# Attention phase: three-bank rotation for the score and exp tiles, per-tile exps, and a new order of projection steps and stack loads

A Trainium2 kernel in raw Bass, reviewed for correctness before it was run.

## The reference

~~~python
import numpy as np
import jax
import jax.numpy as jnp
def _softmax(x, axis=-1):
    return jax.nn.softmax(x, axis=axis)
def _gelu(x):
    return jax.nn.gelu(x, approximate=True)
def _silu(x):
    return jax.nn.silu(x)
def _sigmoid(x):
    return jax.nn.sigmoid(x)
def _layernorm(x, axis=-1, eps=1e-05):
    m = jnp.mean(x, axis=axis, keepdims=True)
    v = jnp.var(x, axis=axis, keepdims=True)
    return (x - m) / jnp.sqrt(v + eps)
def _scatter_add(tgt, idx, src, axis=0):
    return tgt.at[idx].add(src)
def _segment_sum(src, seg, n):
    return jax.ops.segment_sum(src, seg, n)
kernel_name = 'mk_adaln_d1_jaxref_r8_867e32'
def setup_inputs(seed: int=0):
    np.random.seed(seed)
    _w = jnp.asarray
    def _L0_attn_setup():
        import jax, jax.numpy as jnp
        import numpy as np
        import math
        D_MODEL = 128
        NUM_HEADS = 16
        D_K = D_MODEL // NUM_HEADS
        B, S = (2, 256)
        def _linear_weight(key, out_f, in_f):
            return jax.random.normal(key, (out_f, in_f), jnp.float32) * math.sqrt(2.0 / in_f)
        key = jax.random.key(seed)
        ks = jax.random.split(key, 5)
        x = jax.random.normal(ks[0], (B, S, D_MODEL), jnp.float32)
        return {'x': x, 'Wq': _linear_weight(ks[1], D_MODEL, D_MODEL), 'bq': jnp.zeros((D_MODEL,), jnp.float32), 'Wk': _linear_weight(ks[2], D_MODEL, D_MODEL), 'bk': jnp.zeros((D_MODEL,), jnp.float32), 'Wv': _linear_weight(ks[3], D_MODEL, D_MODEL), 'bv': jnp.zeros((D_MODEL,), jnp.float32), 'Wo': _linear_weight(ks[4], D_MODEL, D_MODEL), 'bo': jnp.zeros((D_MODEL,), jnp.float32)}
    _L0_attn_in = _L0_attn_setup()
    def _L0_ffn_setup():
        import jax, jax.numpy as jnp
        import numpy as np
        B, T, E = (2, 256, 128)
        NEXP, TOPK, INTER = (8, 2, 176)
        key = jax.random.key(seed)
        ks = jax.random.split(key, 5)
        s = 0.02
        return {'x': jax.random.normal(ks[0], (B, T, E), dtype=jnp.float32), 'gate_w': jax.random.normal(ks[1], (NEXP, E), dtype=jnp.float32) * s, 'wg': jax.random.normal(ks[2], (NEXP, INTER, E), dtype=jnp.float32) * s, 'wu': jax.random.normal(ks[3], (NEXP, INTER, E), dtype=jnp.float32) * s, 'wd': jax.random.normal(ks[4], (NEXP, E, INTER), dtype=jnp.float32) * s}
    _L0_ffn_in = _L0_ffn_setup()
    _L0_c = _w((lambda *s: np.random.randn(*s).astype(np.float32) * 0.05)(16, 128))
    _L0_wmod = _w((lambda *s: np.random.randn(*s).astype(np.float32) * 0.05)(128, 6 * 128) * 128 ** (-0.5))
    _d = {'L0_attn_x': _L0_attn_in['x'], 'L0_attn_Wq': _L0_attn_in['Wq'], 'L0_attn_bq': _L0_attn_in['bq'], 'L0_attn_Wk': _L0_attn_in['Wk'], 'L0_attn_bk': _L0_attn_in['bk'], 'L0_attn_Wv': _L0_attn_in['Wv'], 'L0_attn_bv': _L0_attn_in['bv'], 'L0_attn_Wo': _L0_attn_in['Wo'], 'L0_attn_bo': _L0_attn_in['bo'], 'L0_ffn_gate_w': _L0_ffn_in['gate_w'], 'L0_ffn_wg': _L0_ffn_in['wg'], 'L0_ffn_wu': _L0_ffn_in['wu'], 'L0_ffn_wd': _L0_ffn_in['wd'], 'L0_c': _L0_c, 'L0_wmod': _L0_wmod}
    _x0 = _d['L0_attn_x']
    _d['L0_attn_x'] = jax.random.normal(jax.random.fold_in(jax.random.key(seed), 1), (16, 512, 128), dtype=_x0.dtype)
    del _x0
    return _d
def reference(L0_attn_x, L0_attn_Wq, L0_attn_bq, L0_attn_Wk, L0_attn_bk, L0_attn_Wv, L0_attn_bv, L0_attn_Wo, L0_attn_bo, L0_ffn_gate_w, L0_ffn_wg, L0_ffn_wu, L0_ffn_wd, L0_c, L0_wmod):
    def _L0_attn_ref(x, Wq, bq, Wk, bk, Wv, bv, Wo, bo):
        import jax, jax.numpy as jnp
        import numpy as np
        import math
        D_MODEL = 128
        NUM_HEADS = 16
        D_K = D_MODEL // NUM_HEADS
        B, S = (2, 256)
        def _linear_weight(key, out_f, in_f):
            return jax.random.normal(key, (out_f, in_f), jnp.float32) * math.sqrt(2.0 / in_f)
        b, s, _ = x.shape
        q = jnp.einsum('bsd,ed->bse', x, Wq) + bq
        k = jnp.einsum('bsd,ed->bse', x, Wk) + bk
        v = jnp.einsum('bsd,ed->bse', x, Wv) + bv
        q = q.reshape(b, s, NUM_HEADS, D_K).transpose(0, 2, 1, 3)
        k = k.reshape(b, s, NUM_HEADS, D_K).transpose(0, 2, 1, 3)
        v = v.reshape(b, s, NUM_HEADS, D_K).transpose(0, 2, 1, 3)
        scores = jnp.einsum('bhqd,bhkd->bhqk', q, k) / math.sqrt(D_K)
        attn = jax.nn.softmax(scores, axis=-1)
        out = jnp.einsum('bhqk,bhkd->bhqd', attn, v)
        out = out.transpose(0, 2, 1, 3).reshape(b, s, D_MODEL)
        return jnp.einsum('bsd,ed->bse', out, Wo) + bo
    def _L0_ffn_ref(x, gate_w, wg, wu, wd):
        import jax, jax.numpy as jnp
        import numpy as np
        B, T, E = (2, 256, 128)
        NEXP, TOPK, INTER = (8, 2, 176)
        scores = jnp.einsum('btd,ed->bte', x, gate_w)
        topk_scores, topk_idx = jax.lax.top_k(scores, TOPK)
        topk_probs = jax.nn.softmax(topk_scores, axis=-1)
        onehot = jax.nn.one_hot(topk_idx, NEXP, dtype=x.dtype)
        gating = jnp.sum(onehot * topk_probs[..., None], axis=-2)
        g = jnp.einsum('btd,eid->btei', x, wg)
        u = jnp.einsum('btd,eid->btei', x, wu)
        h = jax.nn.silu(g) * u
        expert_out = jnp.einsum('btei,edi->bted', h, wd)
        y = jnp.sum(gating[..., None] * expert_out, axis=-2)
        return y
    x = L0_attn_x
    mod = (_silu(L0_c) @ L0_wmod).reshape(L0_c.shape[0], 6, 1, -1)
    sa, ca, ga, sb, cb, gb = (mod[:, 0], mod[:, 1], mod[:, 2], mod[:, 3], mod[:, 4], mod[:, 5])
    ga = (2 * (ga >= 0) - 1) * jnp.maximum(jnp.abs(ga), 0.25)
    gb = (2 * (gb >= 0) - 1) * jnp.maximum(jnp.abs(gb), 0.25)
    h = _layernorm(x, axis=-1) * (1 + ca) + sa
    x = x + ga * _L0_attn_ref(h, L0_attn_Wq, L0_attn_bq, L0_attn_Wk, L0_attn_bk, L0_attn_Wv, L0_attn_bv, L0_attn_Wo, L0_attn_bo)
    h = _layernorm(x, axis=-1) * (1 + cb) + sb
    x = x + gb * _L0_ffn_ref(h, L0_ffn_gate_w, L0_ffn_wg, L0_ffn_wu, L0_ffn_wd)
    return x
_drawn_inputs = setup_inputs
def setup_inputs(seed=0):
    import zlib
    import numpy as np
    out = dict(_drawn_inputs(seed))
    spreads = {'L0_attn_bq': (0.0, 0.687),
     'L0_attn_bk': (0.0, 0.8),
     'L0_attn_bv': (0.0, 0.1),
     'L0_attn_bo': (0.0, 0.327)}
    factors = {'L0_ffn_gate_w': 8.0, 'L0_ffn_wg': 8.0, 'L0_ffn_wu': 8.0, 'L0_ffn_wd': 8.0}
    for name, (base, spread) in spreads.items():
        noise = np.random.default_rng([zlib.crc32(name.encode()), seed]).standard_normal(out[name].shape)
        drawn = base * np.exp(spread * noise) if base else spread * noise
        out[name] = jnp.asarray(drawn.astype(out[name].dtype))
    for name, factor in factors.items():
        out[name] = (out[name] * factor).astype(out[name].dtype)
    return out
~~~

## The kernel before

This version passed the check below.

Parts that the change does not touch are left out, as marked.

~~~python
import math
from contextlib import ExitStack
import concourse.bass as bass
import numpy as np
from concourse import mybir
F32 = mybir.dt.float32
BF16 = mybir.dt.bfloat16
ALU = mybir.AluOpType
ACT = mybir.ActivationFunctionType
AX = mybir.AxisListType
P = 128
NB, S, D = 16, 512, 128
NH, DK = 16, 8
NE, INTER = 8, 176
QT = S // P
NT = NB * QT
HID = NE * INTER
NC = HID // P
EPS = 1e-5
SCALE = 1.0 / math.sqrt(DK)
PAIRS = NH // 2
GROUP = 4
NG = NH // GROUP
NS = NB * NG
TERMS = 6
SIDE = 64
SHIFT = TERMS * DK
VW = 32
STACK_DMAS = 18
PRM = 16
RSTD, NMR, CA, SA, GA, GABO, CB, SB, GB = 0, 4, 8, 9, 10, 11, 12, 13, 14
ST_BANK, S_BANK, PV_BANK, MISC_BANK = 0, 4, 6, 7
ROUTE_STEPS = 21
def lin(f, n, d):
    if d is None:
        return f(n)
    assert f(n + 4) - f(n + 2) == f(n + 2) - f(n)
    return d * (f(n + 2) - f(n)) + f(n)
def wait(eng, sem, f, n, d):
    v = lin(f, n, d)
    if not isinstance(v, int) or v > 0:
        eng.wait_ge(sem, v)
def batch_of(n, d):
    return n if d is None else d * 2 + n
def misc_at(b, k):
    g, r = divmod(k, GROUP)
    s = NG * b + g
    if r == 0:
        step = ("shift", s + 1, NS)
    elif r == 1:
        step = ("o", s - 2, NS)
    else:
        step = {2: ("k", b + 1, NB), 3: ("v", b + 1, NB), 7: ("oT", b - 1, NB), 10: ("y", b - 1, NB),
                11: ("x1", b - 1, NB), 14: ("hT", b + 2, NB), 15: ("q", b + 2, NB)}.get(k)
    return step[:2] if step and 0 <= step[1] < step[2] else None
def misc_order():
    steps = [("hT", 0), ("q", 0)]
    for b in range(-1, NB + 1):
        steps += [misc_at(b, k) for k in range(NH) if misc_at(b, k)]
    return {step: i for i, step in enumerate(steps)}
def misc2_at(n, c):
    step = {3: ("h", n + 1), 4: ("route", n + 1), 6: ("out", n - 1), 8: ("gates", n + 1)}.get(c)
    return step if step and 0 <= step[1] < NB else None
def misc2_order():
    steps = []
    for n in range(-1, NB + 1):
        steps += [misc2_at(n, c) for c in range(NC) if misc2_at(n, c)]
    return {step: i for i, step in enumerate(steps)}
def adaln_block(nc, x, Wq, bq, Wk, bk, Wv, bv, Wo, bo, gate_w, wg, wu, wd, c, wmod,
                ident_c, rows_c, rank_c, out):
    with ExitStack() as ctx:
        def sb(name, shape, dt=F32):
            return ctx.enter_context(nc.sbuf_tensor(name, shape, dt))
        def sem(name):
            return ctx.enter_context(nc.semaphore(name))
        q_parts_d = nc.dram_tensor("q_parts_d", [NB, 3, P, S], BF16, kind="Internal").ap()
        k_parts_d = nc.dram_tensor("k_parts_d", [NB, 3, P, S], BF16, kind="Internal").ap()
        prm_d = nc.dram_tensor("prm_d", [NB, P, PRM], F32, kind="Internal").ap()
        prm2_d = nc.dram_tensor("prm2_d", [NB, P, PRM], F32, kind="Internal").ap()
        x1_d = nc.dram_tensor("x1_d", [NB, S, D], F32, kind="Internal").ap()
        mv_d = nc.dram_tensor("mv_d", [NB, P, QT * 2], F32, kind="Internal").ap()
# ... lines 82 to 145 left out
        ps = ctx.enter_context(nc.psum_tensor("ps", [P, 8, S], F32))
# ... lines 147 to 210 left out
        N_CONSTS = 14
        SETUP_W, SETUP_GC, SETUP_MOD, SETUP_FFN = 0, 1, 2, 3
        FFN_GROUPS = [(w, c0, min(4, NC - c0)) for w in range(3) for c0 in range(0, NC, 4)]
        N_SETUP = SETUP_FFN + len(FFN_GROUPS)
        FIRST, LOOP = 2, (NB - 4) // 2
        block = ctx.enter_context(nc.Block())
        @block.sync
        def _(sp):
# ... lines 219 to 252 left out
            for i in range(2):
                for side in range(2):
                    spare = slice(SIDE * side + SHIFT + 2, SIDE * (side + 1))
                    for st in (q_st[i][side], k_st[i]):
                        sp.dma_start(st[spare, :, :], q_st[i][1 - side][spare, :, :]).then_inc(zeros_stacked, 16)
            def load_x_a(n, d):
                wait(sp, misc_drained, lambda n: at["hT", n - 1] + 1 if n else 0, n, d)
                b = batch_of(n, d)
                sp.dma_start(x_a[:, :, :], x[b].rearrange("(t p) d -> p t d", p=P)).then_inc(xa_loaded, 16)
                sp.dma_start(prm_a[:, :], prm_d[b]).then_inc(xa_loaded, 16)
            def load_x_r(n, d):
                wait(sp, misc_drained, lambda n: at["x1", n - 1] + 1 if n else 0, n, d)
                b = batch_of(n, d)
                sp.dma_start(x_r[:, :, :], x[b].rearrange("(t p) d -> p t d", p=P)).then_inc(xr_loaded, 16)
                sp.dma_start(prm_t[:, :], prm_d[b]).then_inc(xr_loaded, 16)
            def stack_shift(b, g, d):
                wait(sp, misc_drained, lambda b: at["shift", NG * b + g] + 1, b, d)
                for side in range(2):
                    for part in range(2):
                        row = SIDE * side + SHIFT + part
                        src = 2 * QT * (2 * side + part)
                        sp.dma_start(q_st[b % 2][side][row:row + 1, 2 * g:2 * g + 2, :],
                                     shift_t[g % 2][src:src + 2 * QT, :]).then_inc(shift_stacked, 16)
            def store_parts(n, d):
                b = batch_of(n, d)
                for i, (parts, dram) in enumerate(((q_parts, q_parts_d), (k_parts, k_parts_d))):
                    wait(sp, split_ready, lambda n: 2 * n + i + 1, n, d)
                    sp.dma_start(dram[b].rearrange("t r s -> r t s"), parts[:, :, :]).then_inc(parts_stored, 16)
            def load_stacks(n, d):
                b = batch_of(n, d)
                wait(sp, parts_stored, lambda n: 32 * (n + 1), n, d)
                if d is None and n <= 1:
                    sp.wait_ge(ones_stacked, 64)
                    sp.wait_ge(zeros_stacked, 128)
                for side in range(2):
                    lo, hi = SIDE * side, SIDE * (side + 1)
                    sp.dma_start(q_st[n % 2][side][lo + SHIFT:lo + SHIFT + 2, :, :],
                                 q_st[n % 2][1 - side][lo + SHIFT:lo + SHIFT + 2, :, :]).then_inc(stack_ready, 16)
                    for u in range(TERMS // 2):
                        dst = slice(lo + 2 * DK * u, lo + 2 * DK * (u + 1))
                        for st, dram, parts in ((q_st[n % 2][side], q_parts_d, ((0, 0), (1, 1), (0, 2))[u]),
                                                (k_st[n % 2], k_parts_d, ((1, 2), (1, 2), (0, 1))[u])):
                            first, second = parts
                            if first == second:
                                for t in range(2):
                                    sp.dma_start(st[lo + DK * (2 * u + t):lo + DK * (2 * u + t + 1), :, :],
                                                 dram[b, first, lo:hi, :].rearrange("(e j) s -> e j s", e=DK)
                                                 ).then_inc(stack_ready, 16)
                            else:
                                src = dram[b, first:second + 1:second - first, lo:hi, :]
                                sp.dma_start(st[dst, :, :].rearrange("p j s -> p (j s)"),
                                             src.rearrange("t (e j) s -> t e (j s)", e=DK)).then_inc(stack_ready, 16)
            def store_x1(n, d):
                wait(sp, stats_ready, lambda n: n + 1, n, d)
                b = batch_of(n, d)
                sp.dma_start(x1_d[b].rearrange("(t p) d -> p t d", p=P), x1_s[:, :, :]).then_inc(x1_stored, 16)
                sp.dma_start(mv_d[b], mv_b[:, :, :]).then_inc(x1_stored, 16)
            def batch(b, d=None):
                if b + 2 < NB:
                    load_x_a(b + 2, d)
                if 0 <= b < NB:
                    stack_shift(b, 1, d)
                if 0 <= b - 1:
                    load_x_r(b - 1, d)
                if b + 1 < NB:
                    store_parts(b + 1, d)
                if 0 <= b < NB:
                    stack_shift(b, 2, d)
                if b + 1 < NB:
                    load_stacks(b + 1, d)
                if 0 <= b < NB:
                    stack_shift(b, 3, d)
                if 0 <= b - 1:
                    store_x1(b - 1, d)
                if b + 1 < NB:
                    stack_shift(b + 1, 0, d)
            load_x_a(0, None)
            for b in range(-1, FIRST):
                batch(b)
            with sp.Fori(0, LOOP) as d:
                batch(FIRST, d)
                batch(FIRST + 1, d)
            for b in range(FIRST + 2 * LOOP, NB + 1):
                batch(b)
            sp.wait_ge(x1_stored, 32 * NB)
            sp.dma_start(mv[:, :, :].rearrange("p (b t) k -> p b (t k)", b=NB), mv_d.rearrange("b p k -> p b k")
                         ).then_inc(mv_loaded, 16)
            sp.wait_ge(prm2_ready, 1)
            sp.dma_start(prm2_d.rearrange("b p k -> p b k"), prm[:, :, :]).then_inc(prm2_stored, 16)
            sp.wait_ge(prm2_stored, 16)
            def load_x_b(n, d):
                wait(sp, misc2_drained, lambda n: at2["h", n - 1] + 1 if n else 0, n, d)
                b = batch_of(n, d)
                sp.dma_start(x_a[:, :, :], x1_d[b].rearrange("(t p) d -> p t d", p=P)).then_inc(xb_loaded, 16)
                sp.dma_start(prm_a[:, :], prm2_d[b]).then_inc(xb_loaded, 16)
            def load_x_z(n, d):
                wait(sp, misc2_drained, lambda n: at2["out", n - 1] + 1 if n else 0, n, d)
                b = batch_of(n, d)
                sp.dma_start(x_r[:, :, :], x1_d[b].rearrange("(t p) d -> p t d", p=P)).then_inc(z_loaded, 16)
                sp.dma_start(prm_t[:, :], prm2_d[b]).then_inc(z_loaded, 16)
            def store_out(n, d):
                wait(sp, misc2_drained, lambda n: at2["out", n] + 1, n, d)
                sp.dma_start(out[batch_of(n, d)].rearrange("(t p) d -> p t d", p=P), out_s[:, :, :]
                             ).then_inc(out_stored, 16)
            def ffn_block(n, d=None):
                if 0 <= n + 2 < NB:
                    load_x_b(n + 2, d)
# ... lines 360 to 373 left out
        def _(pe):
# ... lines 375 to 380 left out
            for i in range(4):
                mm = pe.transpose(bank[:, P * i:P * (i + 1)], w_nat[:, i, :], ident[:, :])
            mm.then_inc(setup_filled, 1)
            bank = setup_bank(SETUP_GC)
            pe.transpose(bank[:, 0:NE], gw_nat[:, :], ident[0:NE, 0:NE])
            pe.wait_ge(c_ready, 2)
            pe.transpose(bank[:, NE:NE + NB], c_silu[:, :], ident[0:NB, 0:NB])
            pe.transpose(bank[:, 32:36], b_nat[:, :], ident[0:4, 0:4])
            pe.transpose(bank[:, 36:38], b_perm[:, :], ident[0:2, 0:2]).then_inc(setup_filled, 1)
            bank = setup_bank(SETUP_MOD)
            pe.wait_ge(setup_drained, SETUP_GC + 1)
            for i in range(6):
                mm = pe.matmul(bank[:, NB * i:NB * (i + 1)], wmod_s[:, D * i:D * (i + 1)], c_t[:, :],
                               start=True, stop=True)
            mm.then_inc(setup_filled, 1)
            pe.wait_ge(ffn_loaded, 48)
            for i, (w, c0, n) in enumerate(FFN_GROUPS):
                bank = setup_bank(SETUP_FFN + i)
                for m in range(n):
                    mm = pe.transpose(bank[:, P * m:P * (m + 1)], ffn_nat[:, w, P * (c0 + m):P * (c0 + m + 1)],
                                      ident[:, :])
                mm.then_inc(setup_filled, 1)
            pe.wait_ge(setup_drained, N_SETUP)
            pe.wait_ge(fills_done, 6)
            def misc_step(kind, n, g, d):
                key = (lambda n: (kind, NG * n + g)) if kind in ("shift", "o") else (lambda n: (kind, n))
                wait(pe, misc_drained, lambda n: at[key(n)], n, d)
# ... lines 408 to 415 left out
                elif kind == "v":
                    for t in range(QT):
                        mm = pe.matmul(misc[:, P * t:P * (t + 1)], h_t[:, P * t:P * (t + 1)], wvT,
                                       start=True, stop=True)
                elif kind == "shift":
                    wait(pe, shift_ready, lambda n: NG * n + g + 1, n, d)
                    mm = pe.transpose(misc_bf[0:8 * QT, 0:P],
                                      shift[g % 2][:, :, :, :, :].rearrange("p a b c q -> p (a b c q)"), identb[:, :])
                elif kind == "o":
                    wait(pe, pv_taken, lambda n: NG * n + g + 1, n, d)
                    for t in range(QT):
                        mm = pe.transpose(misc[:, P * t:P * (t + 1)], o_aug[g % 2][:, P * t:P * (t + 1)], ident[:, :])
                elif kind == "oT":
                    for t in range(QT):
                        mm = pe.transpose(misc[:, P * t:P * (t + 1)],
                                          o_n[:, t, :, :].rearrange("p h e -> p (h e)"), ident[:, :])
                elif kind == "y":
                    mm = pe.matmul(misc, woT, o_t[:, :], start=True, stop=True)
                elif kind == "x1":
                    for t in range(QT):
                        mm = pe.transpose(misc[:, P * t:P * (t + 1)], z[:, P * t:P * (t + 1)], ident[:, :])
                mm.then_inc(misc_filled, 1)
            def batch(b, d=None):
                for k in range(NH):
                    g, hh = divmod(k, GROUP)
                    s = NG * b + g
                    exps, looks = 0 <= s < NS, 0 <= s + 2 < NS
                    side, j = hh % 2, 2 * g + hh // 2
                    hs, gs, bs = hh ^ 1, (g + 2) % NG, b + (g + 2) // NG
                    side_s, js = hs % 2, 2 * gs + hs // 2
                    for half in range(2):
                        if exps:
                            if hh == 0 and half == 0:
                                wait(pe, shift_stacked, lambda b: 64 * (NG * b + g + 1), b, d)
                            wait(pe, exps_done, lambda b: 2 * (NH * b + k) + half - 1, b, d)
                        for m in range(2):
                            t = 2 * half + m
                            if exps:
                                mm = pe.matmul(ps[:, ST_BANK + t, :], k_st[b % 2][:, j, P * t:P * (t + 1)],
                                               q_st[b % 2][side][:, j, :], start=True, stop=True)
                                if m == 1:
                                    mm.then_inc(st_ready, 1)
                            if looks:
                                if k == 8 and t == 0:
                                    wait(pe, stack_ready, lambda b: 16 * STACK_DMAS * (b + 2), b, d)
                                wait(pe, maxes_done, lambda b: 16 * (NG * b + g + 2) + 4 * hh + t - 1, b, d)
                                pe.matmul(ps[:, S_BANK + m, :], q_st[bs % 2][side_s][:, js, P * t:P * (t + 1)],
                                          k_st[bs % 2][:, js, :], start=True, stop=True).then_inc(scores_ready, 1)
                    if 0 <= s - 1 < NS:
                        gp, bp = (g - 1) % NG, b + (g - 1) // NG
                        if hh == 0:
                            wait(pe, exps_done, lambda b: 8 * (NG * b + g), b, d)
                            wait(pe, pv_taken, lambda b: NG * b + g - 1, b, d)
                            if gp == 0:
                                wait(pe, misc_drained, lambda b: at["v", b] + 1, b, d)
                        for i in range(GROUP):
                            mm = pe.matmul(ps[VW * i:VW * (i + 1), PV_BANK, :], v_aug[bp % 2][:, hh, GROUP * gp + i, :],
                                           probs[:, gp % 2, i, S * hh:S * (hh + 1)], start=(hh == 0), stop=(hh == QT - 1))
                        if hh == QT - 1:
                            mm.then_inc(pv_ready, 1)
                    step = misc_at(b, k)
                    if step:
                        kind, n = step
                        if kind in ("shift", "o"):
                            misc_step(kind, n // NG, n % NG, d)
                        else:
                            misc_step(kind, n, 0, d)
            misc_step("hT", 0, 0, None)
            misc_step("q", 0, 0, None)
            for b in range(-1, FIRST):
                batch(b)
            with pe.Fori(0, LOOP) as d:
                batch(FIRST, d)
                batch(FIRST + 1, d)
            for b in range(FIRST + 2 * LOOP, NB + 1):
                batch(b)
            def misc2_step(kind, n, d):
                wait(pe, misc2_drained, lambda n: at2[kind, n], n, d)
                if kind == "h":
                    wait(pe, xn2_ready, lambda n: n + 1, n, d)
                    for t in range(QT):
                        mm = pe.transpose(misc[:, P * t:P * (t + 1)], x_n[:, t, :], ident[:, :])
                elif kind == "route":
                    for t in range(QT):
                        mm = pe.matmul(misc[:, NE * t:NE * (t + 1)], h2_t[n % 2][:, P * t:P * (t + 1)], gw_t[:, :],
                                       start=True, stop=True)
                elif kind == "gates":
                    wait(pe, route_step, lambda n: ROUTE_STEPS * (n + 1), n, d)
                    for t in range(QT):
                        mm = pe.transpose(misc_bf[0:3 * NE, P * t:P * (t + 1)],
                                          gate_parts[:, t, :, :].rearrange("p a e -> p (a e)"), identb[:, :])
                elif kind == "out":
                    wait(pe, y_taken, lambda n: n + 1, n, d)
                    for t in range(QT):
                        mm = pe.transpose(misc[:, P * t:P * (t + 1)], z[:, P * t:P * (t + 1)], ident[:, :])
                mm.then_inc(misc2_filled, 1)
            def ffn_block(n, d=None):
                for ch in range(NC):
                    if 0 <= n < NB:
# ... lines 515 to 517 left out
                        wait(pe, silu_done, lambda n: NC * n + ch - 1, n, d)
                        pe.matmul(ps[:, par, :], wg_t[:, ch, :], h2_t[n % 2], start=True, stop=True).then_inc(g_ready, 1)
                        wait(pe, su_done, lambda n: NC * n + ch - 1, n, d)
                        pe.matmul(ps[:, 2 + par, :], wu_t[:, ch, :], h2_t[n % 2], start=True, stop=True).then_inc(u_ready, 1)
                        wait(pe, hid_ready, lambda n: NC * n + ch, n, d)
                        pe.matmul(ps[:, 4, :], rows[:, ch, :], gate_t[n % 2][:, :], start=True, stop=True
# ... lines 524 to 542 left out
        def _(act):
# ... lines 544 to 549 left out
            for i in range(2):
                act.copy(w_t[:, i, :].rearrange("p (h e j) -> p j h e", h=2, e=DK),
                         bank[:, P * i:P * (i + 1)].rearrange("p (j h e) -> p j h e", h=2, e=DK))
            act.copy(w_t[:, 2:4, :].rearrange("p a d -> p (a d)"), bank[:, 2 * P:4 * P]).then_inc(setup_drained, 1)
            act.wait_ge(setup_filled, SETUP_GC + 1)
            bank = ps[:, SETUP_GC % 2, :]
            act.copy(gw_t[:, :], bank[:, 0:NE])
            act.copy(bias[:, 2:4], bank[:, 34:36])
            act.copy(bias[:, 0:2], bank[:, 36:38])
            act.copy(c_t[:, :], bank[:, NE:NE + NB]).then_inc(setup_drained, 1)
            act.wait_ge(setup_filled, SETUP_MOD + 1)
            act.copy(mod[:, :, :].rearrange("p a b -> p (a b)"), ps[:, SETUP_MOD % 2, 0:6 * NB]).then_inc(setup_drained, 1)
            for i, (w, c0, n) in enumerate(FFN_GROUPS):
                act.wait_ge(setup_filled, SETUP_FFN + i + 1)
                act.copy((wg_t, wu_t, wd_t)[w][:, c0:c0 + n, :].rearrange("p k d -> p (k d)"),
                         ps[:, (SETUP_FFN + i) % 2, 0:P * n]).then_inc(setup_drained, 1)
            act.wait_ge(var_ready, 1)
            act.activation(rs4[:, 2, :], rs4[:, 1, :], ACT.Sqrt).then_inc(rstd_ready, 1)
            def normalise(n, d, loaded, filled, key, where, ready):
                wait(act, loaded, lambda n: 32 * (n + 1), n, d)
                wait(act, filled, lambda n: where[key, n - 1] + 1 if n else 0, n, d)
                for t in range(QT):
                    ins = act.activation(x_n[:, t, :], x_a[:, t, :], ACT.Identity,
                                         scale=prm_a[:, RSTD + t:RSTD + t + 1], bias=prm_a[:, NMR + t:NMR + t + 1])
                ins.then_inc(ready, 1)
            def misc_drain(kind, n, d):
                wait(act, misc_filled, lambda n: at[kind, n] + 1, n, d)
                if kind == "hT":
                    ins = act.activation(h_t[:, :], misc, ACT.Identity, scale=prm_a[:, CA:CA + 1], bias=prm_a[:, SA:SA + 1])
                elif kind in ("q", "k"):
                    full, high, col = (q32, q_parts[:, 0, :], 0) if kind == "q" else (k32, k_parts[:, 1, :], 1)
                    wait(act, parts_stored, lambda n: 32 * n, n, d)
                    act.activation(full[:, :], misc, ACT.Identity, bias=bias[:, col:col + 1])
                    ins = act.activation(high, misc, ACT.Identity, bias=bias[:, col:col + 1])
                elif kind == "v":
                    wait(act, pv_ready, lambda n: NG * (n - 1), n, d)
                    ins = act.copy(v_aug[n % 2][:, :, :, 0:DK], misc.rearrange("p (t h e) -> p t h e", t=QT, e=DK))
                elif kind == "oT":
                    ins = act.activation(o_t[:, :], misc, ACT.Identity, bias=bias[:, 2:3])
                elif kind == "y":
                    wait(act, xr_loaded, lambda n: 32 * (n + 1), n, d)
                    ins = act.activation(z[:, :], misc, ACT.Identity, scale=prm_t[:, GA:GA + 1], bias=prm_t[:, GABO:GABO + 1])
                ins.then_inc(misc_drained, 1)
            def batch(b, d=None):
                for k in range(NH):
                    g, hh = divmod(k, GROUP)
                    s = NG * b + g
                    if hh == 0 and 0 <= s - 2 < NS:
                        wait(act, pv_ready, lambda b: NG * b + g - 1, b, d)
                        if s - 4 >= 0:
                            wait(act, misc_filled, lambda b: at["o", NG * b + g - 4] + 1, b, d)
                        act.copy(o_aug[g % 2][:, :], ps[:, PV_BANK, :]).then_inc(pv_taken, 1)
                    if 0 <= s < NS:
                        for half in range(2):
                            wait(act, st_ready, lambda b: 2 * (NH * b + k) + half + 1, b, d)
                            act.activation(probs[:, g % 2, hh, 2 * S * half:2 * S * (half + 1)],
                                           ps[:, ST_BANK + 2 * half:ST_BANK + 2 * half + 2, :].rearrange("p a s -> p (a s)"),
                                           ACT.Exp, scale=SCALE).then_inc(exps_done, 1)
                    if k == 12 and b + 2 < NB:
                        normalise(b + 2, d, xa_loaded, misc_filled, "hT", at, xn_ready)
                    step = misc_at(b, k)
                    if step and step[0] in ("hT", "q", "k", "v", "oT", "y"):
                        misc_drain(*step, d)
            normalise(0, None, xa_loaded, misc_filled, "hT", at, xn_ready)
            misc_drain("hT", 0, None)
            misc_drain("q", 0, None)
            for b in range(-1, FIRST):
                batch(b)
            with act.Fori(0, LOOP) as d:
                batch(FIRST, d)
                batch(FIRST + 1, d)
            for b in range(FIRST + 2 * LOOP, NB + 1):
                batch(b)
            act.wait_ge(var2_ready, 1)
            act.activation(rs4[:, 2, :], rs4[:, 1, :], ACT.Sqrt).then_inc(rstd2_ready, 1)
            def ffn_block(n, d=None):
                for ch in range(NC):
                    if 0 <= n < NB:
                        par = (n + ch) % 2
                        wait(act, g_ready, lambda n: NC * n + ch + 1, n, d)
                        wait(act, su_done, lambda n: NC * n + ch - 1, n, d)
                        act.activation(silu[par], ps[:, par, :], ACT.Silu).then_inc(silu_done, 1)
                    if ch == 1 and 0 <= n + 1 < NB:
                        normalise(n + 1, d, xb_loaded, misc2_filled, "h", at2, xn2_ready)
                    if ch == 2 and 0 <= n - 1:
                        wait(act, z_loaded, lambda n: 32 * n, n, d)
                        wait(act, down_done, lambda n: NC * n, n, d)
                        if n - 2 >= 0:
                            wait(act, misc2_filled, lambda n: at2["out", n - 2] + 1, n, d)
                        act.activation(z[:, :], ps[:, 5 + (n - 1) % 2, :], ACT.Identity, scale=prm_t[:, GB:GB + 1]
                                       ).then_inc(y_taken, 1)
                    if ch == 3 and 0 <= n + 1 < NB:
                        wait(act, misc2_filled, lambda n: at2["h", n + 1] + 1, n, d)
                        act.activation(h2_t[(n + 1) % 2], misc, ACT.Identity, scale=prm_a[:, CB:CB + 1], bias=prm_a[:, SB:SB + 1]
                                       ).then_inc(misc2_drained, 1)
                    if ch == 6 and 0 <= n + 1 < NB:
                        wait(act, margin_ready, lambda n: n + 2, n, d)
                        act.activation(top[:, 5, :], top[:, 4, :], ACT.Tanh, scale=0.5).then_inc(tanh_ready, 1)
# ... lines 648 to 655 left out
        def _(dve):
            steps = [0]
            def settled(ins):
                steps[0] += 1
                ins.then_inc(dve_step, 1)
                dve.wait_ge(dve_step, steps[0])
            def moments_to_rstd(asked, answered):
                settled(dve.tensor_scalar(rs4[:, 0, :], mv[:, :, 1], EPS, None, ALU.add))
# ... lines 664 to 694 left out
            settled(dve.tensor_tensor(prm[:, :, GB], sign[:, 1, :], size[:, 1, :], ALU.mult))
            dve.tensor_scalar(prm[:, :, GABO], prm[:, :, GA], bias[:, 3:4], None, ALU.mult).then_inc(prm_ready, 1)
            def misc_drain(kind, n, g, d):
                key = (lambda n: (kind, NG * n + g)) if kind in ("shift", "o") else (lambda n: (kind, n))
                if kind == "shift":
                    wait(dve, misc_filled, lambda n: at[key(n)] + 1, n, d)
                    wait(dve, shift_stacked, lambda n: 64 * (NG * n + g - 1), n, d)
                    dve.tensor_copy(shift_t[g % 2][:, :], misc_bf[0:8 * QT, 0:P]).then_inc(misc_drained, 1)
                elif kind == "o":
                    wait(dve, misc_filled, lambda n: at[key(n)] + 1, n, d)
                    v = misc.rearrange("p (t i e) -> p t i e", t=QT, i=GROUP)
                    dve.reciprocal(o_rs[:, :, :], v[:, :, :, DK]).then_inc(o_rs_ready, 1)
                    wait(dve, o_rs_ready, lambda n: NG * n + g + 1, n, d)
                    dve.tensor_tensor(o_n[:, :, GROUP * g:GROUP * (g + 1), :], v[:, :, :, 0:DK],
                                      o_rs[:, :, :].unsqueeze(3).to_broadcast([P, QT, GROUP, DK]), ALU.mult
                                      ).then_inc(misc_drained, 1)
                elif kind == "x1":
                    wait(dve, misc_filled, lambda n: at[key(n)] + 1, n, d)
                    wait(dve, xr_loaded, lambda n: 32 * (n + 1), n, d)
                    wait(dve, x1_stored, lambda n: 32 * n, n, d)
                    dve.tensor_tensor(x1_s[:, :, :].rearrange("p t d -> p (t d)"), misc,
                                      x_r[:, :, :].rearrange("p t d -> p (t d)"), ALU.add).then_inc(misc_drained, 1)
                    wait(dve, misc_drained, lambda n: at[key(n)] + 1, n, d)
                    for t in range(QT):
                        ins = dve.bn_stats(st_b[:, t, :], x1_s[:, t, :])
                    ins.then_inc(x1_stats, 1)
            def batch(b, d=None):
                for k in range(NH):
                    g, hh = divmod(k, GROUP)
                    s = NG * b + g
                    if k == 12 and 0 <= b - 1:
                        wait(dve, x1_stats, lambda b: b, b, d)
                    if 0 <= s + 2 < NS:
                        hs = hh ^ 1
                        for t in range(QT):
                            wait(dve, scores_ready, lambda b: 16 * (NG * b + g + 2) + 4 * hh + t + 1, b, d)
                            dve.tensor_reduce(maxes[g % 2][:, hs % 2, hs // 2, t:t + 1], ps[:, S_BANK + t % 2, :],
                                              AX.X, ALU.max).then_inc(maxes_done, 1)
                        if hh == GROUP - 1:
                            wait(dve, maxes_done, lambda b: 16 * (NG * b + g + 3), b, d)
                            if s >= 0:
                                wait(dve, misc_filled, lambda b: at["shift", NG * b + g] + 1, b, d)
                            m = maxes[g % 2][:, :, :, :].rearrange("p a c q -> p a (c q)")
                            high, low = (shift[g % 2][:, :, i, :, :].rearrange("p a c q -> p a (c q)") for i in range(2))
                            dve.tensor_scalar(high, m, -1.0, None, ALU.mult).then_inc(shift_high, 1)
                            wait(dve, shift_high, lambda b: NG * b + g + 3, b, d)
                            dve.scalar_tensor_tensor(low, m, -1.0, high, ALU.mult, ALU.subtract).then_inc(shift_ready, 1)
                    if k == 12 and 0 <= b - 1:
                        for t in range(QT):
                            ins = dve.bn_aggr(mv_b[:, t, :], st_b[:, t, :])
                        ins.then_inc(stats_ready, 1)
                    step = misc_at(b, k)
                    if step and step[0] in ("shift", "o"):
                        misc_drain(step[0], step[1] // NG, step[1] % NG, d)
                    elif step and step[0] == "x1":
                        misc_drain(step[0], step[1], 0, d)
            for b in range(-1, FIRST):
                batch(b)
# ... lines 753 to 761 left out
            def router(n, d):
# ... lines 763 to 792 left out
                assert done[0] == ROUTE_STEPS
            def ffn_block(n, d=None):
                for ch in range(NC):
                    if 0 <= n < NB:
                        par = (n + ch) % 2
                        wait(dve, silu_done, lambda n: NC * n + ch + 1, n, d)
                        wait(dve, u_ready, lambda n: NC * n + ch + 1, n, d)
                        dve.tensor_tensor(su[par], silu[par], ps[:, 2 + par, :], ALU.mult).then_inc(su_done, 1)
                        wait(dve, su_done, lambda n: NC * n + ch + 1, n, d)
                        wait(dve, gate_ready, lambda n: NC * n + ch + 1, n, d)
                        before = {0: 1, 1: 1, 2: 4}.get(ch, 2)
                        wait(dve, down_done, lambda n: NC * n + ch - before, n, d)
                        dve.tensor_tensor(hid[ch % 3], su[par], ps[:, 4, :], ALU.mult).then_inc(hid_ready, 1)
                    if ch == 4 and 0 <= n + 1 < NB:
                        wait(dve, misc2_filled, lambda n: at2["route", n + 1] + 1, n, d)
# ... lines 808 to 828 left out
        def _(pool):
            pool.memset(ones_rows, 1.0).then_inc(ones_ready, 1)
            for i in range(2):
                for side in range(2):
                    pool.memset(q_st[i][side][SIDE * (1 - side):SIDE * (2 - side), :, :], 0.0).then_inc(zeros_ready, 1)
                    pool.wait_ge(zeros_ready, 2 * i + side + 1)
            for i in range(2):
                pool.memset(v_aug[i][:, :, :, DK + 1:VW], 0.0).then_inc(fills_done, 1)
# ... lines 837 to 840 left out
            def split(kind, n, d):
# ... lines 842 to 848 left out
                pool.tensor_tensor(parts[:, low, :], rest[:, :], parts[:, mid, :], ALU.subtract).then_inc(split_ready, 1)
            def batch(b, d=None):
                if b + 1 < NB:
                    split("q", b + 1, d)
# ... lines 853 to 860 left out
_INS = ["L0_attn_x", "L0_attn_Wq", "L0_attn_bq", "L0_attn_Wk", "L0_attn_bk", "L0_attn_Wv", "L0_attn_bv",
# ... lines 862 to 868 left out
def kernel(**inputs):
# ... lines 870 to 874 left out
    args = [nc.dram_tensor(name, a.shape, mybir.dt.from_np(a.dtype), kind="ExternalInput").ap()
            for name, a in arrays.items()]
    args.append(nc.dram_tensor("out", (NB, S, D), F32, kind="ExternalOutput").ap())
# ... lines 878 to 881 left out
~~~

## The change

The two streams of 512-column score tiles, one feeding the exps and one feeding the row maxima, each rotate through three PSUM banks instead of four and two. Each tile is handed over separately, so TensorE can run up to three tiles ahead of ScalarE and VectorE. `turn` gives a tile's bank and the distance back to that bank's previous tile, restarting every batch so that the two-batch loop body stays periodic. The K projection moves next to Q one batch earlier, the oT, y, x1, hT and q steps in the shared bank move up, and the sync queue stores the parts and loads the next stacks sooner.

~~~diff
--- before.py
+++ after.py
@@ -28,9 +28,10 @@
 VW = 32
 STACK_DMAS = 18
 PRM = 16
 RSTD, NMR, CA, SA, GA, GABO, CB, SB, GB = 0, 4, 8, 9, 10, 11, 12, 13, 14
-ST_BANK, S_BANK, PV_BANK, MISC_BANK = 0, 4, 6, 7
+ST_BANK, S_BANK, PV_BANK, MISC_BANK = 0, 3, 6, 7
+TURN = 3
 ROUTE_STEPS = 21
 def lin(f, n, d):
     if d is None:
         return f(n)
@@ -41,21 +42,25 @@
     if not isinstance(v, int) or v > 0:
         eng.wait_ge(sem, v)
 def batch_of(n, d):
     return n if d is None else d * 2 + n
+def turn(i):
+    last = NH * QT - 1
+    before = i - TURN if i >= TURN else max(j for j in range(last + 1) if j % TURN == i % TURN) - last - 1
+    return i % TURN, i - before
 def misc_at(b, k):
     g, r = divmod(k, GROUP)
     s = NG * b + g
     if r == 0:
         step = ("shift", s + 1, NS)
     elif r == 1:
         step = ("o", s - 2, NS)
     else:
-        step = {2: ("k", b + 1, NB), 3: ("v", b + 1, NB), 7: ("oT", b - 1, NB), 10: ("y", b - 1, NB),
-                11: ("x1", b - 1, NB), 14: ("hT", b + 2, NB), 15: ("q", b + 2, NB)}.get(k)
+        step = {3: ("v", b + 1, NB), 6: ("oT", b - 1, NB), 7: ("y", b - 1, NB), 10: ("x1", b - 1, NB),
+                11: ("hT", b + 2, NB), 14: ("q", b + 2, NB), 15: ("k", b + 2, NB)}.get(k)
     return step[:2] if step and 0 <= step[1] < step[2] else None
 def misc_order():
-    steps = [("hT", 0), ("q", 0)]
+    steps = [("hT", 0), ("q", 0), ("k", 0)]
     for b in range(-1, NB + 1):
         steps += [misc_at(b, k) for k in range(NH) if misc_at(b, k)]
     return {step: i for i, step in enumerate(steps)}
 def misc2_at(n, c):
@@ -311,17 +316,15 @@
                 if b + 2 < NB:
                     load_x_a(b + 2, d)
                 if 0 <= b < NB:
                     stack_shift(b, 1, d)
+                if b + 1 < NB:
+                    store_parts(b + 1, d)
+                    load_stacks(b + 1, d)
                 if 0 <= b - 1:
                     load_x_r(b - 1, d)
-                if b + 1 < NB:
-                    store_parts(b + 1, d)
                 if 0 <= b < NB:
                     stack_shift(b, 2, d)
-                if b + 1 < NB:
-                    load_stacks(b + 1, d)
-                if 0 <= b < NB:
                     stack_shift(b, 3, d)
                 if 0 <= b - 1:
                     store_x1(b - 1, d)
                 if b + 1 < NB:
@@ -442,30 +445,27 @@
                     exps, looks = 0 <= s < NS, 0 <= s + 2 < NS
                     side, j = hh % 2, 2 * g + hh // 2
                     hs, gs, bs = hh ^ 1, (g + 2) % NG, b + (g + 2) // NG
                     side_s, js = hs % 2, 2 * gs + hs // 2
-                    for half in range(2):
+                    for t in range(QT):
                         if exps:
-                            if hh == 0 and half == 0:
+                            if hh == 0 and t == 0:
                                 wait(pe, shift_stacked, lambda b: 64 * (NG * b + g + 1), b, d)
-                            wait(pe, exps_done, lambda b: 2 * (NH * b + k) + half - 1, b, d)
-                        for m in range(2):
-                            t = 2 * half + m
-                            if exps:
-                                mm = pe.matmul(ps[:, ST_BANK + t, :], k_st[b % 2][:, j, P * t:P * (t + 1)],
-                                               q_st[b % 2][side][:, j, :], start=True, stop=True)
-                                if m == 1:
-                                    mm.then_inc(st_ready, 1)
-                            if looks:
-                                if k == 8 and t == 0:
-                                    wait(pe, stack_ready, lambda b: 16 * STACK_DMAS * (b + 2), b, d)
-                                wait(pe, maxes_done, lambda b: 16 * (NG * b + g + 2) + 4 * hh + t - 1, b, d)
-                                pe.matmul(ps[:, S_BANK + m, :], q_st[bs % 2][side_s][:, js, P * t:P * (t + 1)],
-                                          k_st[bs % 2][:, js, :], start=True, stop=True).then_inc(scores_ready, 1)
+                            bank, ago = turn(QT * k + t)
+                            wait(pe, exps_done, lambda b: QT * (NH * b + k) + t + 1 - ago, b, d)
+                            pe.matmul(ps[:, ST_BANK + bank, :], k_st[b % 2][:, j, P * t:P * (t + 1)],
+                                      q_st[b % 2][side][:, j, :], start=True, stop=True).then_inc(st_ready, 1)
+                        if looks:
+                            if k == 8 and t == 0:
+                                wait(pe, stack_ready, lambda b: 16 * STACK_DMAS * (b + 2), b, d)
+                            bank, ago = turn(QT * (GROUP * gs + hh) + t)
+                            wait(pe, maxes_done, lambda b: 16 * (NG * b + g + 2) + 4 * hh + t + 1 - ago, b, d)
+                            pe.matmul(ps[:, S_BANK + bank, :], q_st[bs % 2][side_s][:, js, P * t:P * (t + 1)],
+                                      k_st[bs % 2][:, js, :], start=True, stop=True).then_inc(scores_ready, 1)
                     if 0 <= s - 1 < NS:
                         gp, bp = (g - 1) % NG, b + (g - 1) // NG
                         if hh == 0:
-                            wait(pe, exps_done, lambda b: 8 * (NG * b + g), b, d)
+                            wait(pe, exps_done, lambda b: 16 * (NG * b + g), b, d)
                             wait(pe, pv_taken, lambda b: NG * b + g - 1, b, d)
                             if gp == 0:
                                 wait(pe, misc_drained, lambda b: at["v", b] + 1, b, d)
                         for i in range(GROUP):
@@ -481,8 +481,9 @@
                         else:
                             misc_step(kind, n, 0, d)
             misc_step("hT", 0, 0, None)
             misc_step("q", 0, 0, None)
+            misc_step("k", 0, 0, None)
             for b in range(-1, FIRST):
                 batch(b)
             with pe.Fori(0, LOOP) as d:
                 batch(FIRST, d)
@@ -599,21 +600,21 @@
                         if s - 4 >= 0:
                             wait(act, misc_filled, lambda b: at["o", NG * b + g - 4] + 1, b, d)
                         act.copy(o_aug[g % 2][:, :], ps[:, PV_BANK, :]).then_inc(pv_taken, 1)
                     if 0 <= s < NS:
-                        for half in range(2):
-                            wait(act, st_ready, lambda b: 2 * (NH * b + k) + half + 1, b, d)
-                            act.activation(probs[:, g % 2, hh, 2 * S * half:2 * S * (half + 1)],
-                                           ps[:, ST_BANK + 2 * half:ST_BANK + 2 * half + 2, :].rearrange("p a s -> p (a s)"),
+                        for t in range(QT):
+                            wait(act, st_ready, lambda b: QT * (NH * b + k) + t + 1, b, d)
+                            act.activation(probs[:, g % 2, hh, S * t:S * (t + 1)], ps[:, ST_BANK + turn(QT * k + t)[0], :],
                                            ACT.Exp, scale=SCALE).then_inc(exps_done, 1)
-                    if k == 12 and b + 2 < NB:
+                    if k == 8 and b + 2 < NB:
                         normalise(b + 2, d, xa_loaded, misc_filled, "hT", at, xn_ready)
                     step = misc_at(b, k)
                     if step and step[0] in ("hT", "q", "k", "v", "oT", "y"):
                         misc_drain(*step, d)
             normalise(0, None, xa_loaded, misc_filled, "hT", at, xn_ready)
             misc_drain("hT", 0, None)
             misc_drain("q", 0, None)
+            misc_drain("k", 0, None)
             for b in range(-1, FIRST):
                 batch(b)
             with act.Fori(0, LOOP) as d:
                 batch(FIRST, d)
@@ -727,9 +728,10 @@
                     if 0 <= s + 2 < NS:
                         hs = hh ^ 1
                         for t in range(QT):
                             wait(dve, scores_ready, lambda b: 16 * (NG * b + g + 2) + 4 * hh + t + 1, b, d)
-                            dve.tensor_reduce(maxes[g % 2][:, hs % 2, hs // 2, t:t + 1], ps[:, S_BANK + t % 2, :],
+                            bank = turn(QT * (GROUP * ((g + 2) % NG) + hh) + t)[0]
+                            dve.tensor_reduce(maxes[g % 2][:, hs % 2, hs // 2, t:t + 1], ps[:, S_BANK + bank, :],
                                               AX.X, ALU.max).then_inc(maxes_done, 1)
                         if hh == GROUP - 1:
                             wait(dve, maxes_done, lambda b: 16 * (NG * b + g + 3), b, d)
                             if s >= 0:
~~~

## The check

The check is the build for the chip, then a run in the instruction-level simulator with its race detector on. The run must end, and the outputs must be finite and agree with the reference within bounds. The ways it can end:

A. it passes
B. a data race: two accesses to the same memory (SBUF, PSUM or DRAM) that nothing orders, a PSUM bank conflict among them
C. a semaphore race: a wait that different increments can meet, or an increment or clear that is not ordered with a wait and can change what the wait sees
D. deadlock or hang: instructions wait on each other for ever, whether the build finds the cycle, the simulator stops, or the run times out
E. NaN or inf turns up in an output or on the way
F. wrong values: finite, but they differ from the reference by more than the check allows
G. a read of memory that was never written or still holds another tile's data, or an access out of bounds
H. the build refuses the kernel: no space, an operand or instruction that the hardware rules do not allow, or a check of the builder such as low-precision accumulation
I. the chip stops the program with an error

## The review, before the run

**Bank rotation.** `turn(i)` covers i = 0..63 in a batch. For i ≥ 3 the distance `ago` is 3. At the start of a batch, i=0 follows tile 63 in bank 0 (`ago` 1), i=1 follows 61 in bank 1 (`ago` 4), and i=2 follows 62 in bank 2 (`ago` 4). With G = 64b+4k+t, the wait `QT * (NH * b + k) + t + 1 - ago` asks for exactly the exp of tile G−ago. In batch 0 the first three values are 0, −2 and −1, so they are skipped. ScalarE waits for G+1 on `st_ready`, now incremented once per matmul, and reads `turn(QT * k + t)[0]`, the same bank.

The maxima stream uses `QT * (GROUP * gs + hh) + t` on TensorE and `(g + 2) % NG` on VectorE, which are the same index. Its wait base `16 * (NG * b + g + 2) + 4 * hh` is the matching global count. Banks 0–2, 3–5, 6 and 7 do not overlap. `ago` = 1 at a batch boundary only serialises: ScalarE reaches that exp without needing anything later from TensorE.

**probs and PV.** There are 16 exps per group, so `16 * (NG * b + g)` covers every group through s−1, and the total of 1024 is reached at b=16. Overwriting `probs[:, g % 2]` follows an `st_ready` that TensorE issues after the PV matmuls of group s−2.

**Order of the shared bank.** The slots 3, 6, 7, 10, 11, 14, 15 avoid residues 0 and 1. The prelude runs hT, q, k on both engines, matching `misc_order`. `("k", 0)` appears once and k(15) falls in batch 13. Batches 1 to 13 each hold 15 steps, so the linear waits hold for the looped batches 2..13.

- oT at slot 6 needs o(4b−1), drained at slot 5. The next write of `o_n` is at slot 9.
- `h_t` written at slot 11 is read at 14, 15 and slot 3 of the next batch, before it is rewritten at slot 11.
- `x_n` is normalised at slot 8 for hT at 11, guarded by `xa_loaded` and the previous hT fill.
- `z` is written at 7 and read at 10. `x1_stats` is awaited at 12, after x1 at 10.

**Split buffers.** k(n) now drains right after q(n). Both wait for `parts_stored` ≥ 32n, which needs both stores of batch n−1 and therefore both earlier splits. `q32`, `k32` and the parts are free by then. SP issues those stores early in batch n−2, before ScalarE's slots 14 and 15.

**Earlier stack load: least trusted.** `load_stacks(b + 1)` overwrites the stacks of batch b−1, including their shift rows. Only `stack_shift(b, 1, d)` now stands before it, where `stack_shift(b, 2, d)` used to. That earlier call waits for shift 4b+1, which TensorE transposes at batch b, slot 0, after all score matmuls of batch b−1. The Trainium skill's TensorE page says matmuls complete in program order, so those reads have ended.

Matmuls at slots 0–7 of batch b read only `q_st[b % 2]` and `k_st[b % 2]`. The first read of the new stack is at slot 8, behind `stack_ready` ≥ 288·(b+2). Zeroing of the shift rows precedes that wait, and `stack_shift(b+1, 0)` comes after slot 12.

**Deadlock.** In SP batch b, `store_parts(b+1)` and `load_stacks(b+1)` depend on drains at slots 14 and 15 of batch b−1. `load_x_r(b-1)` depends on x1(b−2) in batch b−1, and is needed at slot 7. `stack_shift(b,2)` is needed at slot 8 and `stack_shift(b,3)` at slot 12. `store_x1` needs VectorE at slot 12, whose scores need `load_stacks(b+1)` and `stack_shift(b,3)`, both already issued. No cycle is found.

**Semaphore counts.** TensorE waits for shift n to be stacked before filling shift n+1, so increments of different groups do not mix. Fills and drains of bank 7 remain strictly alternating.

**Phase change.** The FFN reuses banks 0–6. TensorE has by then waited on all exps, on `pv_taken` through the o steps, and on VectorE's later drains.

**Numerics and shapes.** Exps cover [128, 512] instead of [128, 1024] with the same values and layout. The elided Pool split is unchanged and is assumed to wait on its own `at[kind, n]`.

A 88%, B 4%, C 1%, D 3%, E 0.5%, F 2%, G 0.5%, H 0.8%, I 0.2%.

Forecast: A

## The result

The version passed the check.

## Which parts matter

Each of these was run through the same check:

- the change without its part at lines 315 to 463 (from `if 0 <= b - 1:`) of the kernel before: read memory that it had not written, or went out of bounds ("RuntimeError: Attempt to read data for psum tensor ps (id: 1) accessed memory that's uninitialized")
- the change without its part at lines 467 to 467 (from `wait(pe, exps_done, lambda b: 8 * (NG * b + g), b, d)`) of the kernel before: passed the check
- the change without its part at lines 485 to 608 (from `for b in range(-1, FIRST):`) of the kernel before: deadlocked ("DeadlockException: Deadlock detected! / simulate(): machine quiescent with 68 timeline(s) still parked — deadlock: /   core 0 I-4346: parked on SemWait { wait: SyncWait { sync_type: semaphore, id: 121, ant_name: Some("misc_filled"), wait_mode: sem_ge_imm, wait_value: Some(3), wait_reg: None }, receive_overhead_ns: 8 }")

## Why

**Rotation of the score banks.** `turn` returns a bank and the distance to that bank's previous tile. On TensorE a tile with global number G = 64b + 4k + t waits with `wait(pe, exps_done, lambda b: QT * (NH * b + k) + t + 1 - ago, b, d)`. That count is G + 1 − ago, so the last exp that read this bank has finished.

Inside a batch `ago` is 3. At the first three tiles of a batch it is 1, 4 and 4, because 64 is not a multiple of 3 and the rotation restarts. A constant 3 would have been the small slip. Tile 0 would then wait only for the earlier batch's tile 61, while bank 0 was last used by tile 63. That variant was not run. The restart also keeps the bank numbers equal in both halves of the two-batch loop body.

**Writer and reader must agree on the bank.** The maxima stream computes its index from `gs` on TensorE and from `(g + 2) % NG` on VectorE, and the two are equal. The run without the part at lines 315 to 463 restores `ps[:, S_BANK + m, :]` on TensorE and leaves VectorE on `turn`. With `S_BANK` at 3, TensorE writes banks 3 and 4 for the scores.

In batch −1 the exps do not run yet, and VectorE's third tile reads bank 5, which neither the setup lines printed nor TensorE has written. The reported read of uninitialised `ps` fits that. The message does not name the instruction, and that part also covers the sync queue's order.

**The shared bank's order.** `misc_order` now starts hT, q, k, so `at["k", 0]` is 2 and `at["v", 0]` is 3. The run without the part at lines 485 to 608 drops `misc_step("k", 0, 0, None)` on TensorE but keeps the drain on ScalarE. It also restores the exps of half a slot and `normalise` at `k == 12`, which stand after the drain of k in ScalarE's program.

In code order, TensorE fills hT and q and reaches v in batch −1, where it waits for `misc_drained` at 3. ScalarE drains hT and q and then waits in the drain of k for `misc_filled` at 3. The next fill is TensorE's v, which waits for ScalarE's drain of k, while that drain waits for the fill. The message shows `misc_filled` with value 3.

**probs and the PV matmuls.** The wait `16 * (NG * b + g)` is correct, and the check did not need it. The run that kept `8 * (NG * b + g)` passed. While `exps` holds, the fourth tile of the same slot has already waited for 16s + 1 exps.

At s = 64 no tile waits remain. There `wait(pe, pv_taken, lambda b: NG * b + g - 1, b, d)` asks for 63. ScalarE's 63rd copy stands after all 1024 exps in its program, so this case rests on ScalarE finishing them in order.

**Earlier stack load.** `load_stacks(b + 1)` overwrites the buffers of batch b − 1. Ahead of it on the sync queue, `stack_shift(b, 1, d)` waits for a shift that TensorE transposes at slot 0 of batch b, after every score matmul of batch b − 1.

A second ordering appears to exist. The load waits for the stored parts of k(b + 1), whose fill is at slot 15 of batch b − 1, after that slot's score matmuls. This leans on the Pool split's wait, which is left out above. Neither ordering was removed alone, so the runs do not show which one is needed.

**Not settled.** The slot changes for oT, y, x1 and hT, and the move of `normalise` to `k == 8`, were not isolated. Their safety rests on reading the code and on the passing run.

## On a chip

The pass says nothing about whether the change is faster. By the Trainium skill's ScalarE page an ACTIVATE pays a fixed cost besides its time per element, and the code now issues twice as many exps of half the width, so the gain from deeper rotation has to be measured on a chip.

## The review in hindsight

The forecast of A was right. The deciding step was the arithmetic on `turn`: the `ago` values 1, 4 and 4 at the batch start, and the check that the index on TensorE and on VectorE is "the same index". The run with the old TensorE loop failed in a way that fits a mismatch there. The line "The prelude runs hT, q, k on both engines, matching `misc_order`" likewise names the pairing whose loss deadlocked.

One point went unsaid. The review says "`16 * (NG * b + g)` covers every group through s−1", which is right, and does not mention that other waits imply it. The run with the factor 8 passed, because the tile waits and the `pv_taken` wait already order the exps before the PV matmuls; the `pv_taken` line stands directly below. For the stack load the review names only the ordering through `stack_shift(b, 1, d)`. The place of k(b + 1) at slot 15 of batch b − 1, after that slot's score matmuls, gives what looks like a second one.

## What to carry to other kernels

When a buffer rotation changes length, recompute the bank index on both the writer and the reader, and work out the wait distance where the rotation restarts. When a step moves in a shared sequence, check that every engine's prelude has it: a drain left without its fill stopped the kernel on a count one too high. Before calling a wait the guard of a buffer, look for other waits that already imply it, since a wait with half the count passed here; a pass alone does not show that a wait is redundant.
